# A change to a kernel

A Trainium2 kernel in raw Bass. Each change is traced through the code before it is run; then its result is given, and at the end why.

## The inputs

From the reference program:

~~~python
kernel_name = 'mk_dlrm_tower_d1_rec_r8_cd48e0'
~~~

The reference program's inputs, by name, type and shape:

~~~text
r_dense_features: float32 [512, 128]
ids: int32 [512, 26]
tbl_0: float32 [12500, 128]
tbl_1: float32 [125000, 128]
tbl_2: float32 [1250, 128]
tbl_3: float32 [1000, 128]
tbl_4: float32 [1250, 128]
tbl_5: float32 [12500, 128]
tbl_6: float32 [1000, 128]
tbl_7: float32 [1000, 128]
tbl_8: float32 [12500, 128]
tbl_9: float32 [1250, 128]
tbl_10: float32 [1250, 128]
tbl_11: float32 [12500, 128]
tbl_12: float32 [1250, 128]
tbl_13: float32 [1000, 128]
tbl_14: float32 [1000, 128]
tbl_15: float32 [1000, 128]
tbl_16: float32 [1250, 128]
tbl_17: float32 [1000, 128]
tbl_18: float32 [12500, 128]
tbl_19: float32 [12500, 128]
tbl_20: float32 [1250, 128]
tbl_21: float32 [12500, 128]
tbl_22: float32 [1250, 128]
tbl_23: float32 [12500, 128]
tbl_24: float32 [1000, 128]
tbl_25: float32 [1250, 128]
W_top1: float32 [607, 512]
b_top1: float32 [512]
W_top2: float32 [512, 256]
b_top2: float32 [256]
W_top3: float32 [256, 1]
~~~

## The kernel

This version passes the check below.

~~~python
from contextlib import ExitStack
import concourse.bass as bass
import numpy as np
from concourse import mybir
ALU = mybir.AluOpType
ACT = mybir.ActivationFunctionType
F32 = mybir.dt.float32
BF16 = mybir.dt.bfloat16
F16 = mybir.dt.float16
I32 = mybir.dt.int32
U32 = mybir.dt.uint32
P = 128
D = 128
BATCH = 512
TILES = BATCH // P
N_TABLES = 26
HOT_TABLES = [3, 6, 7, 13, 14, 15, 17, 24]
N_HOT = len(HOT_TABLES)
MIXED = N_HOT - 1
MIXED_FROM = 1
GATHERED = [HOT_TABLES[MIXED]] + [t for t in range(N_TABLES) if t not in HOT_TABLES]
N_GATHERED = len(GATHERED)
SLOTS = N_TABLES + 1
FIRST_GATHERED = 1 + MIXED
SLOT_FEATURE = [0] + [1 + t for t in HOT_TABLES[:MIXED]] + [1 + t for t in GATHERED]
HOT_ROWS = 1000
HOT_CHUNKS = 8
HOT_PARTS = HOT_ROWS // HOT_CHUNKS
HALF_TABLE = HOT_CHUNKS * D // 2
SIDE = SLOTS - 1
QUADS = 4
QUAD = 32
GROUPS = P // QUADS
UNITS = 2
UNIT_GROUPS = GROUPS // UNITS
LAST = TILES - 1
def pair_blocks():
    blocks, first = [], 0
    while first < SIDE:
        end = min(SIDE, first + P // (SIDE - first))
        blocks.append((first, end))
        first = end
    return blocks
BLOCKS = pair_blocks()
CHUNKS = len(BLOCKS)
BLOCK_ROWS = [(end - first) * (SIDE - first) for first, end in BLOCKS]
H1, H2 = 512, 256
WARM_UP = 11
H1_TILES, H2_TILES = H1 // P, H2 // P
SET = 4
SET_OF = [(i, min(i + SET, N_GATHERED)) for i in range(0, N_GATHERED, SET)]
SETS = len(SET_OF)
ORDER = [
    ("hot", 0), ("hot", 1), ("turn", 0, 0), ("hot", 2), ("turn", 0, 1), ("hot", 3), ("turn", 0, 2), ("hot", 4),
    ("turn", 0, 3), ("turn", 0, 4), ("hot", 5), ("turn", 1, 0), ("turn", 1, 1), ("hot", 6), ("turn", 1, 2),
    ("gram", 0, 0), ("gram", 0, 1), ("hot", 7), ("turn", 1, 3), ("turn", 1, 4), ("dense", 0), ("gram", 1, 0),
    ("gram", 1, 1), ("turn", 2, 0), ("turn", 2, 1), ("mlp1", 0), ("turn", 2, 2), ("turn", 2, 3), ("mlp2", 0),
    ("turn", 2, 4), ("dense", 1), ("gram", 2, 0), ("gram", 2, 1), ("mlp1", 1), ("turn", 3, 0), ("turn", 3, 1),
    ("mlp2", 1), ("dense", 2), ("turn", 3, 2), ("mlp1", 2), ("turn", 3, 3), ("turn", 3, 4), ("dense", 3),
    ("gram", 3, 0), ("gram", 3, 1), ("mlp3", 0), ("mlp2", 2), ("mlp1", 3), ("mlp2", 3), ("mlp3", 1),
]
def hot_from(i):
    return MIXED_FROM * P if i == MIXED else 0
def tables_of(t, q):
    first, end = SET_OF[q]
    return (max(first, 1), end) if t >= MIXED_FROM else (first, end)
def dve_turns(at):
    return at > SETS and at % 2 == 1
def pair_row(a, b):
    a, b = min(a, b), max(a, b)
    return D + a * (SLOTS - 1) - a * (a - 1) // 2 + (b - a - 1)
def build(nc, dense_t, ids, hot_ids, tables, hot_tables, w1_pairs, w1_dense, w2, w3, b1, b2, ident, hot_row, y):
    with ExitStack() as ctx:
        def sb(name, shape, dt):
            return ctx.enter_context(nc.sbuf_tensor(name, shape, dt))
        def psum(name, shape, dt=F32):
            return ctx.enter_context(nc.psum_tensor(name, shape, dt))
        def sem(name):
            return ctx.enter_context(nc.semaphore(name))
        vec = sb("vec", [P, BATCH, SLOTS], F32)
        rows = sb("rows", [P, 2, N_GATHERED, D], F32)
        ids_sb = sb("ids_sb", [P, TILES, N_GATHERED], I32)
        hot_ids_sb = sb("hot_ids_sb", [HOT_PARTS, 2, BATCH], I32)
        hot_ids_f = sb("hot_ids_f", [HOT_PARTS, 2, BATCH], F16)
        one_hot = sb("one_hot", [HOT_PARTS, 2, HOT_CHUNKS, BATCH], BF16)
        table = sb("table", [HOT_PARTS, 3, HOT_CHUNKS * D], F32)
        rest1 = sb("rest1", [HOT_PARTS, 2, HOT_CHUNKS * D], F32)
        rest2 = sb("rest2", [HOT_PARTS, 2, HOT_CHUNKS * D], F32)
        gram_sb = sb("gram_sb", [SIDE, 2, SIDE, P], F32)
        pair = sb("pair", [P, 2, CHUNKS, P], F32)
        warm = sb("warm", [P, BATCH], BF16)
        dense_sb = sb("dense_sb", [P, BATCH], F32)
        w1p = sb("w1p", [P, CHUNKS, H1], F32)
        w1d = sb("w1d", [P, 2, H1], F32)
        w1s = w1d[:, 0, :]
        w2_sb = sb("w2_sb", [P, H1_TILES, H2], F32)
        small = sb("small", [P, H2_TILES + H1_TILES + H2_TILES], F32)
        w3_sb = small[:, 0:H2_TILES]
        b1_sb = small[:, H2_TILES:H2_TILES + H1_TILES]
        b2_sb = small[:, H2_TILES + H1_TILES:]
        ident_sb = sb("ident_sb", [P, P], F32)
        hot_row_sb = sb("hot_row_sb", [P, HOT_CHUNKS], F32)
        h1_sb = sb("h1_sb", [P, 2, H1_TILES, P], F32)
        h2_sb = sb("h2_sb", [P, H2_TILES, 2, P], F32)
        y_sb = sb("y_sb", [1, BATCH], F32)
        turn_ps = psum("turn_ps", [P, 2, 512])
        hot_ps = psum("hot_ps", [P, 2, BATCH])
        gram_ps = psum("gram_ps", [P, 2, 512])
        h1_ps = psum("h1_ps", [P, 2, 512])
        ids_in = sem("ids_in")
        hot_ids_in = [sem(f"hot_ids_in{i}") for i in range(N_HOT)]
        table_in = [sem(f"table_in{i}") for i in range(N_HOT)]
        hot_row_in = sem("hot_row_in")
        ident_in = sem("ident_in")
        dense_in = sem("dense_in")
        w1d_in = sem("w1d_in")
        w1p_in = sem("w1p_in")
        pairs_in = [[sem(f"pairs_in{t}_{c}") for c in range(CHUNKS)] for t in range(TILES)]
        mlp_in = sem("mlp_in")
        rows_in = [[sem(f"rows_in{t}_{q}") for q in range(SETS)] for t in range(TILES)]
        warm_set = sem("warm_set")
        dense_set = sem("dense_set")
        w1_summed = sem("w1_summed")
        ids_cast = sem("ids_cast")
        hot_ready = sem("hot_ready")
        rest1_ready = sem("rest1_ready")
        rest2_ready = sem("rest2_ready")
        hot_done = sem("hot_done")
        hot_out = sem("hot_out")
        turn_done = sem("turn_done")
        act_turned = sem("act_turned")
        dve_turned = sem("dve_turned")
        gram_done = sem("gram_done")
        act_pairs = sem("act_pairs")
        dve_pairs = sem("dve_pairs")
        h1_low_done = sem("h1_low_done")
        h1_high_done = sem("h1_high_done")
        act_h1 = sem("act_h1")
        dve_h1 = sem("dve_h1")
        h2_low_done = sem("h2_low_done")
        h2_high_done = sem("h2_high_done")
        act_h2 = sem("act_h2")
        dve_h2 = sem("dve_h2")
        mlp3_done = sem("mlp3_done")
        y_set = sem("y_set")
        y_stored = sem("y_stored")
        def sample_slots(t):
            return vec[:, t * P:(t + 1) * P, :].rearrange("d (j g) s -> d j g s", j=QUADS)
        def h1_tile(m):
            return h1_ps[:, m // 2, (m % 2) * P:(m % 2 + 1) * P]
        def h2_tile(m):
            return hot_ps[:, m, 0:P]
        y_row = hot_ps[0:1, 0, P:3 * P]
        def gram_slot(t, u):
            return (t * UNITS + u) % 2
        def turned(engine, n, of=None):
            if of is None or not dve_turns(of):
                engine.wait_ge(act_turned, sum(not dve_turns(i) for i in range(n)))
            if of is None or dve_turns(of):
                if any(dve_turns(i) for i in range(n)):
                    engine.wait_ge(dve_turned, sum(dve_turns(i) for i in range(n)))
        def turn_copy(copy, t, q):
            first, end = tables_of(t, q)
            return copy(vec[:, t * P:(t + 1) * P, FIRST_GATHERED + first:FIRST_GATHERED + end],
                        turn_ps[:, (t * SETS + q) % 2, 0:(end - first) * P].rearrange("d (n b) -> d b n", b=P))
        def pairs_moved(engine, t):
            for c in range(CHUNKS):
                engine.wait_ge(pairs_in[t][c], 16)
        def gram_copy(copy, t, u, j):
            src = gram_ps[QUAD * j:QUAD * j + SIDE, gram_slot(t, u), 0:UNIT_GROUPS * SIDE]
            at = j * GROUPS + u * UNIT_GROUPS
            return copy(gram_sb[:, t % 2, :, at:at + UNIT_GROUPS], src.rearrange("f (g r) -> f r g", r=SIDE))
        block = ctx.enter_context(nc.Block())
        @block.sync
        def _(sp):
            sp.dma_start(ids_sb[:, :, :], ids).then_inc(ids_in, 16)
            for i in range(N_HOT):
                if i >= 2:
                    sp.wait_ge(ids_cast, i - 1)
                sp.dma_start(hot_ids_sb[:, i % 2, :], hot_ids[i].partition_broadcast(HOT_PARTS)
                             ).then_inc(hot_ids_in[i], 16)
                if i >= 3:
                    sp.wait_ge(hot_done, i - 2)
                    sp.wait_ge(rest1_ready, 2 * (i - 2))
                sp.dma_start(table[:, i % 3, :], hot_tables[i].rearrange("(p c) d -> p (c d)", c=HOT_CHUNKS)
                             ).then_inc(table_in[i], 16)
                if i == 0:
                    sp.dma_start(ident_sb[:, :], ident).then_inc(ident_in, 16)
                if i == 2:
                    sp.dma_start(dense_sb[:, :], dense_t).then_inc(dense_in, 16)
                    sp.dma_start(w1d[:, :, :], w1_dense).then_inc(w1d_in, 16)
                    sp.dma_start(w1p[:, :, :], w1_pairs).then_inc(w1p_in, 16)
                    sp.dma_start(w2_sb[:, :, :], w2.rearrange("(c p) m -> p c m", p=P)).then_inc(mlp_in, 16)
                    sp.dma_start(small[:, 0:H2_TILES], w3).then_inc(mlp_in, 16)
                    sp.dma_start(small[:, H2_TILES:H2_TILES + H1_TILES], b1).then_inc(mlp_in, 16)
                    sp.dma_start(small[:, H2_TILES + H1_TILES:], b2).then_inc(mlp_in, 16)
            for t in range(TILES):
                sp.wait_ge(act_pairs, UNITS * (t + 1))
                sp.wait_ge(dve_pairs, UNITS * (t + 1))
                if t >= 2:
                    sp.wait_ge(h1_high_done, t - 1)
                for c, (first, end) in enumerate(BLOCKS):
                    sp.dma_start(pair[0:BLOCK_ROWS[c], t % 2, c, :], gram_sb[first:end, t % 2, first:SIDE, :]
                                 ).then_inc(pairs_in[t][c], 16)
            sp.wait_ge(y_set, TILES // 2)
            sp.dma_start(y, y_sb[:, :]).then_inc(y_stored, 16)
            sp.wait_ge(y_stored, 16)
        @block.gpsimd
        def _(pool):
            pool.wait_ge(ids_in, 16)
            for t in range(TILES):
                for q in range(SETS):
                    first, end = tables_of(t, q)
                    if t >= 2:
                        pool.wait_ge(turn_done, (t - 2) * SETS + q + 1)
                    for n in range(first, end):
                        pool.indirect_dma_start(
                            rows[:, t % 2, n, :], None, tables[n],
                            bass.IndirectOffsetOnAxis(ids_sb[:, t, n:n + 1].bitcast(U32), 0),
                        ).then_inc(rows_in[t][q], 16)
        @block.tensor
        def _(pe):
            def hot(i):
                start = hot_from(i)
                pe.wait_ge(table_in[i], 16)
                if i >= 2:
                    pe.wait_ge(hot_out, i - 1)
                parts = [table[:, i % 3], rest1[:, i % 2], rest2[:, i % 2]]
                ready = [None, rest1_ready, rest2_ready]
                for n in range(3):
                    high = parts[n].bitcast(BF16).rearrange("p (c d h) -> p c d h", d=D, h=2)[:, :, :, 1]
                    for c in range(HOT_CHUNKS):
                        if n == 0:
                            pe.wait_ge(hot_ready, i * HOT_CHUNKS + c + 1)
                        elif c * D % HALF_TABLE == 0:
                            pe.wait_ge(ready[n], 2 * i + c * D // HALF_TABLE + 1)
                        mm = pe.matmul(hot_ps[:, i % 2, start:], high[:, c, :], one_hot[:, i % 2, c, start:],
                                       start=(n == 0 and c == 0), stop=(n == 2 and c == HOT_CHUNKS - 1))
                mm.then_inc(hot_done, 1)
            def turn(t, q):
                first, end = tables_of(t, q)
                at = t * SETS + q
                if at == 0:
                    pe.wait_ge(ident_in, 16)
                pe.wait_ge(rows_in[t][q], 16 * (end - first))
                if at >= 2:
                    turned(pe, at - 1, at - 2)
                for n in range(first, end):
                    mm = pe.transpose(turn_ps[:, at % 2, (n - first) * P:(n - first + 1) * P], rows[:, t % 2, n, :],
                                      ident_sb[:, :])
                mm.then_inc(turn_done, 1)
            def grams_read(n):
                pe.wait_ge(act_pairs, n)
                pe.wait_ge(dve_pairs, n)
            def gram(t, u):
                turned(pe, (t + 1) * SETS)
                if t == 0:
                    pe.wait_ge(hot_out, MIXED)
                    pe.wait_ge(dense_set, 1)
                else:
                    grams_read(UNITS * (t - 1) + u + 1)
                if t == MIXED_FROM:
                    pe.wait_ge(hot_out, N_HOT)
                of = sample_slots(t)
                for g in range(UNIT_GROUPS):
                    for j in range(QUADS):
                        own = of[:, j, u * UNIT_GROUPS + g, :]
                        mm = pe.matmul(gram_ps[QUAD * j:QUAD * j + SIDE, gram_slot(t, u), g * SIDE:(g + 1) * SIDE],
                                       own[:, 0:SIDE], own[:, 1:SLOTS], start=True, stop=True)
                mm.then_inc(gram_done, 1)
            def dense(t):
                if t == 0:
                    pe.wait_ge(w1_summed, 1)
                else:
                    pe.wait_ge(act_h1, t)
                    pe.wait_ge(dve_h1, t)
                for m in range(H1_TILES):
                    pe.matmul(h1_tile(m), w1s[:, m * P:(m + 1) * P], dense_sb[:, t * P:(t + 1) * P],
                              start=(m % 2 == 0), stop=False, skip_group_check=True)
            def mlp1(t):
                if t == 0:
                    pe.wait_ge(w1p_in, 16)
                def add(m, c):
                    k = BLOCK_ROWS[c]
                    return pe.matmul(h1_tile(m), w1p[0:k, c, m * P:(m + 1) * P], pair[0:k, t % 2, c, :],
                                     start=False, stop=(c == CHUNKS - 1), skip_group_check=True)
                for c in range(CHUNKS - 2):
                    pe.wait_ge(pairs_in[t][c], 16)
                    for m in range(H1_TILES):
                        add(m, c)
                pe.wait_ge(pairs_in[t][CHUNKS - 2], 16)
                pe.wait_ge(pairs_in[t][CHUNKS - 1], 16)
                for m in range(H1_TILES):
                    add(m, CHUNKS - 2)
                    mm = add(m, CHUNKS - 1)
                    if m == 1:
                        mm.then_inc(h1_low_done, 1)
                mm.then_inc(h1_high_done, 1)
            def mlp2(t):
                if t == 0:
                    pe.wait_ge(mlp_in, 64)
                else:
                    pe.wait_ge(act_h2, t)
                    pe.wait_ge(dve_h2, t)
                    if t >= 2:
                        pe.wait_ge(y_set, t // 2)
                def add(m, c):
                    return pe.matmul(h2_tile(m), w2_sb[:, c, m * P:(m + 1) * P],
                                     h1_sb[:, t % 2, c, :], start=(c == 0), stop=(c == H1_TILES - 1))
                pe.wait_ge(act_h1, t + 1)
                for c in (0, 1):
                    add(0, c)
                    add(1, c)
                pe.wait_ge(dve_h1, t + 1)
                add(0, 2)
                add(0, 3).then_inc(h2_low_done, 1)
                add(1, 2)
                add(1, 3).then_inc(h2_high_done, 1)
            def mlp3(p):
                def add(c):
                    return pe.matmul(y_row, w3_sb[:, c:c + 1], h2_sb[:, c, :, :],
                                     start=(c == 0), stop=(c == H2_TILES - 1))
                pe.wait_ge(act_h2, 2 * (p + 1))
                add(0)
                pe.wait_ge(dve_h2, 2 * (p + 1))
                add(1).then_inc(mlp3_done, 1)
            def keep(n, hots, t):
                pe.wait_ge(hot_out, hots)
                if t:
                    pe.wait_ge(dve_h2, t)
                for _ in range(n):
                    pe.matmul(hot_ps[:, 1, 0:256], warm[:, 0:P], warm[:, 0:256], start=True, stop=True)
            pe.wait_ge(warm_set, 1)
            for _ in range(WARM_UP):
                pe.matmul(hot_ps[:, 1, :], warm[:, 0:P], warm[:, :], start=True, stop=True)
            steps = {"hot": hot, "turn": turn, "gram": gram, "dense": dense, "keep": keep, "mlp1": mlp1,
                     "mlp2": mlp2, "mlp3": mlp3}
            for name, *args in ORDER:
                steps[name](*args)
        @block.scalar
        def _(act):
            act.dma_start(hot_row_sb[:, :], hot_row).then_inc(hot_row_in, 16)
            def hot(i):
                act.wait_ge(hot_done, i + 1)
                act.copy(vec[:, hot_from(i):, 1 + i], hot_ps[:, i % 2, hot_from(i):]).then_inc(hot_out, 1)
            def turn(t, q):
                at = t * SETS + q
                if not dve_turns(at):
                    act.wait_ge(turn_done, at + 1)
                    turn_copy(act.copy, t, q).then_inc(act_turned, 1)
            def gram(t, u):
                act.wait_ge(gram_done, t * UNITS + u + 1)
                if t >= 2:
                    pairs_moved(act, t - 2)
                for j in (0, 1):
                    last = gram_copy(act.copy, t, u, j)
                last.then_inc(act_pairs, 1)
            def mlp1(t):
                act.wait_ge(h1_low_done, t + 1)
                if t == 0:
                    act.wait_ge(mlp_in, 64)
                if t >= 2:
                    act.wait_ge(h2_high_done, t - 1)
                for m in (0, 1):
                    last = act.activation(h1_sb[:, t % 2, m, :], h1_tile(m), ACT.Relu, bias=b1_sb[:, m:m + 1])
                last.then_inc(act_h1, 1)
            def dense(t):
                pass
            def keep(n, hots, t):
                pass
            def mlp2(t):
                act.wait_ge(h2_low_done, t + 1)
                if t >= 2:
                    act.wait_ge(mlp3_done, t // 2)
                act.activation(h2_sb[:, 0, t % 2, :], h2_tile(0), ACT.Relu, bias=b2_sb[:, 0:1]).then_inc(act_h2, 1)
            def mlp3(p):
                act.wait_ge(mlp3_done, p + 1)
                act.copy(y_sb[:, 2 * p * P:2 * (p + 1) * P], y_row).then_inc(y_set, 1)
            steps = {"hot": hot, "turn": turn, "gram": gram, "dense": dense, "keep": keep, "mlp1": mlp1,
                     "mlp2": mlp2, "mlp3": mlp3}
            for name, *args in ORDER:
                steps[name](*args)
        @block.vector
        def _(dve):
            def prepare_hot(i):
                start = hot_from(i)
                if i == 0:
                    dve.wait_ge(hot_row_in, 16)
                dve.wait_ge(hot_ids_in[i], 16)
                if i >= 2:
                    dve.wait_ge(hot_done, i - 1)
                dve.tensor_copy(hot_ids_f[:, i % 2, start:], hot_ids_sb[:, i % 2, start:]).then_inc(ids_cast, 1)
                dve.wait_ge(ids_cast, i + 1)
                for c in range(HOT_CHUNKS):
                    dve.tensor_scalar(one_hot[:, i % 2, c, start:], hot_ids_f[:, i % 2, start:],
                                      hot_row_sb[0:HOT_PARTS, c:c + 1], None, ALU.is_equal).then_inc(hot_ready, 1)
                dve.wait_ge(table_in[i], 16)
                for h in range(2):
                    half = table[:, i % 3, h * HALF_TABLE:(h + 1) * HALF_TABLE]
                    dve.tensor_tensor(rest1[:, i % 2, h * HALF_TABLE:(h + 1) * HALF_TABLE], half, high_half(half),
                                      ALU.subtract).then_inc(rest1_ready, 1)
                for h in range(2):
                    dve.wait_ge(rest1_ready, 2 * i + h + 1)
                    half = rest1[:, i % 2, h * HALF_TABLE:(h + 1) * HALF_TABLE]
                    dve.tensor_tensor(rest2[:, i % 2, h * HALF_TABLE:(h + 1) * HALF_TABLE], half, high_half(half),
                                      ALU.subtract).then_inc(rest2_ready, 1)
            def high_half(x):
                return x.bitcast(BF16).rearrange("p (n h) -> p n h", h=2)[:, :, 1]
            def hot(i):
                if i + 2 < N_HOT:
                    prepare_hot(i + 2)
                if i == 1:
                    dve.wait_ge(dense_in, 16)
                    dve.tensor_copy(vec[:, :, 0], dense_sb[:, :]).then_inc(dense_set, 1)
                    dve.wait_ge(w1d_in, 16)
                    dve.tensor_tensor(w1s[:, :], w1d[:, 0, :], w1d[:, 1, :], ALU.add).then_inc(w1_summed, 1)
            def turn(t, q):
                at = t * SETS + q
                if dve_turns(at):
                    dve.wait_ge(turn_done, at + 1)
                    turn_copy(dve.tensor_copy, t, q).then_inc(dve_turned, 1)
            def gram(t, u):
                dve.wait_ge(gram_done, t * UNITS + u + 1)
                if t >= 2:
                    pairs_moved(dve, t - 2)
                for j in (2, 3):
                    last = gram_copy(dve.tensor_copy, t, u, j)
                last.then_inc(dve_pairs, 1)
            def mlp1(t):
                dve.wait_ge(h1_high_done, t + 1)
                if t == 0:
                    dve.wait_ge(mlp_in, 64)
                if t >= 2:
                    dve.wait_ge(h2_high_done, t - 1)
                for m in (2, 3):
                    last = dve.tensor_scalar(h1_sb[:, t % 2, m, :], h1_tile(m), b1_sb[:, m:m + 1], 0.0,
                                             ALU.add, ALU.max)
                last.then_inc(dve_h1, 1)
            def dense(t):
                pass
            def keep(n, hots, t):
                pass
            def mlp2(t):
                dve.wait_ge(h2_high_done, t + 1)
                if t >= 2:
                    dve.wait_ge(mlp3_done, t // 2)
                dve.tensor_scalar(h2_sb[:, 1, t % 2, :], h2_tile(1), b2_sb[:, 1:2], 0.0,
                                  ALU.add, ALU.max).then_inc(dve_h2, 1)
            def mlp3(p):
                pass
            dve.memset(warm[:, :], 0.0).then_inc(warm_set, 1)
            prepare_hot(0)
            prepare_hot(1)
            steps = {"hot": hot, "turn": turn, "gram": gram, "dense": dense, "keep": keep, "mlp1": mlp1,
                     "mlp2": mlp2, "mlp3": mlp3}
            for name, *args in ORDER:
                steps[name](*args)
def kernel(**inputs):
    import concourse.bacc as bacc
    from concourse.bass_utils import run_bass_kernel_spmd
    a = {k: np.asarray(v) for k, v in inputs.items()}
    w1 = a["W_top1"]
    w1_pairs = np.zeros((P, CHUNKS, H1), np.float32)
    for c, (first, end) in enumerate(BLOCKS):
        for left in range(first, end):
            for right in range(left, SIDE):
                w1_pairs[(left - first) * (SIDE - first) + right - first, c] = w1[
                    pair_row(SLOT_FEATURE[left], SLOT_FEATURE[right + 1])]
    ids = a["ids"].reshape(TILES, P, N_TABLES)
    arrays = {
        "dense_t": a["r_dense_features"].T,
        "ids": ids[:, :, GATHERED].transpose(1, 0, 2),
        "hot_ids": a["ids"][:, HOT_TABLES].T,
        "w1_pairs": w1_pairs,
        "w1_dense": np.stack([w1[0:D], w1[-D:]], axis=1),
        "w2": a["W_top2"],
        "w3": a["W_top3"].reshape(H2_TILES, P).T,
        "b1": a["b_top1"].reshape(H1_TILES, P).T,
        "b2": a["b_top2"].reshape(H2_TILES, P).T,
        "ident": np.eye(P, dtype=np.float32),
        "hot_row": np.arange(P * HOT_CHUNKS, dtype=np.float32).reshape(P, HOT_CHUNKS),
    }
    arrays |= {f"tbl_{t}": a[f"tbl_{t}"] for t in range(N_TABLES)}
    arrays = {k: np.ascontiguousarray(v) for k, v in arrays.items()}
    nc = bacc.Bacc("TRN2", target_bir_lowering=False, num_devices=1)
    aps = {k: nc.dram_tensor(k, v.shape, mybir.dt.from_np(v.dtype), kind="ExternalInput").ap()
           for k, v in arrays.items()}
    y = nc.dram_tensor("y", (BATCH, 1), F32, kind="ExternalOutput").ap()
    build(nc, aps["dense_t"], aps["ids"], aps["hot_ids"], [aps[f"tbl_{t}"] for t in GATHERED],
          [aps[f"tbl_{t}"] for t in HOT_TABLES], aps["w1_pairs"], aps["w1_dense"], aps["w2"], aps["w3"],
          aps["b1"], aps["b2"], aps["ident"], aps["hot_row"], y.rearrange("b o -> o b"))
    r = run_bass_kernel_spmd(nc, [arrays], core_ids=[0])
    return r.results[0]["y"]
~~~

## The check

Each version is built for the chip and then run in the instruction-level simulator with its race detector on. The run must end, and the outputs must be finite and agree with the reference within bounds. A version can fail by a data race, a semaphore race, a deadlock, NaN or inf, wrong values, a read of memory that it has not written, or a refusal by the build. The simulator fills memory that was never written with NaN and refuses most reads of bytes that still belong to an earlier tile.

## Change 1, to the kernel above

~~~diff
--- before.py
+++ after.py
@@ -16,13 +16,11 @@
 N_TABLES = 26
 HOT_TABLES = [3, 6, 7, 13, 14, 15, 17, 24]
 N_HOT = len(HOT_TABLES)
-MIXED = N_HOT - 1
-MIXED_FROM = 1
-GATHERED = [HOT_TABLES[MIXED]] + [t for t in range(N_TABLES) if t not in HOT_TABLES]
+GATHERED = [t for t in range(N_TABLES) if t not in HOT_TABLES]
 N_GATHERED = len(GATHERED)
 SLOTS = N_TABLES + 1
-FIRST_GATHERED = 1 + MIXED
-SLOT_FEATURE = [0] + [1 + t for t in HOT_TABLES[:MIXED]] + [1 + t for t in GATHERED]
+FIRST_GATHERED = 1 + N_HOT
+SLOT_FEATURE = [0] + [1 + t for t in HOT_TABLES] + [1 + t for t in GATHERED]
 HOT_ROWS = 1000
 HOT_CHUNKS = 8
 HOT_PARTS = HOT_ROWS // HOT_CHUNKS
@@ -33,37 +31,34 @@
 GROUPS = P // QUADS
 UNITS = 2
 UNIT_GROUPS = GROUPS // UNITS
-LAST = TILES - 1
-def pair_blocks():
-    blocks, first = [], 0
-    while first < SIDE:
-        end = min(SIDE, first + P // (SIDE - first))
-        blocks.append((first, end))
-        first = end
-    return blocks
-BLOCKS = pair_blocks()
-CHUNKS = len(BLOCKS)
-BLOCK_ROWS = [(end - first) * (SIDE - first) for first, end in BLOCKS]
+CHUNK_BLOCKS = [[(4, 9), (20, 23)], [(0, 4), (14, 16)], [(9, 12), (12, 14), (16, 20), (23, 26)]]
+CHUNKS = len(CHUNK_BLOCKS)
+BLOCKS = []
+for _chunk, _blocks in enumerate(CHUNK_BLOCKS):
+    _row = 0
+    for _first, _end in _blocks:
+        BLOCKS.append((_chunk, _row, _first, _end))
+        _row += (_end - _first) * (SIDE - _first)
+    assert _row == P
+SP_LAST_BLOCKS, POOL_LAST_BLOCKS = BLOCKS[:4], BLOCKS[4:]
+assert sorted(left for _, _, first, end in BLOCKS for left in range(first, end)) == list(range(SIDE))
 H1, H2 = 512, 256
 WARM_UP = 11
 H1_TILES, H2_TILES = H1 // P, H2 // P
+RESULTS = [(0, TILES - 1), (TILES - 1, TILES)]
 SET = 4
 SET_OF = [(i, min(i + SET, N_GATHERED)) for i in range(0, N_GATHERED, SET)]
 SETS = len(SET_OF)
 ORDER = [
     ("hot", 0), ("hot", 1), ("turn", 0, 0), ("hot", 2), ("turn", 0, 1), ("hot", 3), ("turn", 0, 2), ("hot", 4),
     ("turn", 0, 3), ("turn", 0, 4), ("hot", 5), ("turn", 1, 0), ("turn", 1, 1), ("hot", 6), ("turn", 1, 2),
-    ("gram", 0, 0), ("gram", 0, 1), ("hot", 7), ("turn", 1, 3), ("turn", 1, 4), ("dense", 0), ("gram", 1, 0),
-    ("gram", 1, 1), ("turn", 2, 0), ("turn", 2, 1), ("mlp1", 0), ("turn", 2, 2), ("turn", 2, 3), ("mlp2", 0),
-    ("turn", 2, 4), ("dense", 1), ("gram", 2, 0), ("gram", 2, 1), ("mlp1", 1), ("turn", 3, 0), ("turn", 3, 1),
-    ("mlp2", 1), ("dense", 2), ("turn", 3, 2), ("mlp1", 2), ("turn", 3, 3), ("turn", 3, 4), ("dense", 3),
-    ("gram", 3, 0), ("gram", 3, 1), ("mlp3", 0), ("mlp2", 2), ("mlp1", 3), ("mlp2", 3), ("mlp3", 1),
+    ("turn", 1, 3), ("hot", 7), ("turn", 1, 4), ("turn", 2, 0), ("gram", 0, 0), ("gram", 0, 1), ("gram", 1, 0),
+    ("gram", 1, 1), ("turn", 2, 1), ("turn", 2, 2), ("turn", 2, 3), ("turn", 2, 4), ("dense", 0),
+    ("gram", 2, 0), ("gram", 2, 1), ("mlp1", 0), ("turn", 3, 0), ("mlp2", 0), ("turn", 3, 1), ("dense", 1),
+    ("mlp1", 1), ("turn", 3, 2), ("dense", 2), ("mlp1", 2), ("turn", 3, 3), ("turn", 3, 4), ("dense", 3),
+    ("gram", 3, 0), ("gram", 3, 1), ("mlp2", 1), ("mlp2", 2), ("mlp3", 0), ("mlp1", 3), ("mlp2", 3),
+    ("mlp3", 1),
 ]
-def hot_from(i):
-    return MIXED_FROM * P if i == MIXED else 0
-def tables_of(t, q):
-    first, end = SET_OF[q]
-    return (max(first, 1), end) if t >= MIXED_FROM else (first, end)
 def dve_turns(at):
     return at > SETS and at % 2 == 1
 def pair_row(a, b):
@@ -101,7 +96,7 @@
         ident_sb = sb("ident_sb", [P, P], F32)
         hot_row_sb = sb("hot_row_sb", [P, HOT_CHUNKS], F32)
         h1_sb = sb("h1_sb", [P, 2, H1_TILES, P], F32)
-        h2_sb = sb("h2_sb", [P, H2_TILES, 2, P], F32)
+        h2_sb = sb("h2_sb", [P, H2_TILES, TILES, P], F32)
         y_sb = sb("y_sb", [1, BATCH], F32)
         turn_ps = psum("turn_ps", [P, 2, 512])
         hot_ps = psum("hot_ps", [P, 2, BATCH])
@@ -150,7 +145,9 @@
             return h1_ps[:, m // 2, (m % 2) * P:(m % 2 + 1) * P]
         def h2_tile(m):
             return hot_ps[:, m, 0:P]
-        y_row = hot_ps[0:1, 0, P:3 * P]
+        def y_row(p):
+            first, end = RESULTS[p]
+            return hot_ps[0:1, 0, P:(1 + end - first) * P]
         def gram_slot(t, u):
             return (t * UNITS + u) % 2
         def turned(engine, n, of=None):
@@ -160,12 +157,20 @@
                 if any(dve_turns(i) for i in range(n)):
                     engine.wait_ge(dve_turned, sum(dve_turns(i) for i in range(n)))
         def turn_copy(copy, t, q):
-            first, end = tables_of(t, q)
+            first, end = SET_OF[q]
             return copy(vec[:, t * P:(t + 1) * P, FIRST_GATHERED + first:FIRST_GATHERED + end],
                         turn_ps[:, (t * SETS + q) % 2, 0:(end - first) * P].rearrange("d (n b) -> d b n", b=P))
         def pairs_moved(engine, t):
             for c in range(CHUNKS):
-                engine.wait_ge(pairs_in[t][c], 16)
+                engine.wait_ge(pairs_in[t][c], 16 * len(CHUNK_BLOCKS[c]))
+        def move_pairs(engine, t, blocks):
+            engine.wait_ge(act_pairs, UNITS * (t + 1))
+            engine.wait_ge(dve_pairs, UNITS * (t + 1))
+            if t >= 2:
+                engine.wait_ge(h1_high_done, t - 1)
+            for c, row, first, end in blocks:
+                engine.dma_start(pair[row:row + (end - first) * (SIDE - first), t % 2, c, :],
+                                 gram_sb[first:end, t % 2, first:SIDE, :]).then_inc(pairs_in[t][c], 16)
         def gram_copy(copy, t, u, j):
             src = gram_ps[QUAD * j:QUAD * j + SIDE, gram_slot(t, u), 0:UNIT_GROUPS * SIDE]
             at = j * GROUPS + u * UNIT_GROUPS
@@ -195,22 +200,15 @@
                     sp.dma_start(small[:, H2_TILES:H2_TILES + H1_TILES], b1).then_inc(mlp_in, 16)
                     sp.dma_start(small[:, H2_TILES + H1_TILES:], b2).then_inc(mlp_in, 16)
             for t in range(TILES):
-                sp.wait_ge(act_pairs, UNITS * (t + 1))
-                sp.wait_ge(dve_pairs, UNITS * (t + 1))
-                if t >= 2:
-                    sp.wait_ge(h1_high_done, t - 1)
-                for c, (first, end) in enumerate(BLOCKS):
-                    sp.dma_start(pair[0:BLOCK_ROWS[c], t % 2, c, :], gram_sb[first:end, t % 2, first:SIDE, :]
-                                 ).then_inc(pairs_in[t][c], 16)
-            sp.wait_ge(y_set, TILES // 2)
+                move_pairs(sp, t, BLOCKS if t < TILES - 1 else SP_LAST_BLOCKS)
+            sp.wait_ge(y_set, len(RESULTS))
             sp.dma_start(y, y_sb[:, :]).then_inc(y_stored, 16)
             sp.wait_ge(y_stored, 16)
         @block.gpsimd
         def _(pool):
             pool.wait_ge(ids_in, 16)
             for t in range(TILES):
-                for q in range(SETS):
-                    first, end = tables_of(t, q)
+                for q, (first, end) in enumerate(SET_OF):
                     if t >= 2:
                         pool.wait_ge(turn_done, (t - 2) * SETS + q + 1)
                     for n in range(first, end):
@@ -218,10 +216,10 @@
                             rows[:, t % 2, n, :], None, tables[n],
                             bass.IndirectOffsetOnAxis(ids_sb[:, t, n:n + 1].bitcast(U32), 0),
                         ).then_inc(rows_in[t][q], 16)
+            move_pairs(pool, TILES - 1, POOL_LAST_BLOCKS)
         @block.tensor
         def _(pe):
             def hot(i):
-                start = hot_from(i)
                 pe.wait_ge(table_in[i], 16)
                 if i >= 2:
                     pe.wait_ge(hot_out, i - 1)
@@ -234,11 +232,11 @@
                             pe.wait_ge(hot_ready, i * HOT_CHUNKS + c + 1)
                         elif c * D % HALF_TABLE == 0:
                             pe.wait_ge(ready[n], 2 * i + c * D // HALF_TABLE + 1)
-                        mm = pe.matmul(hot_ps[:, i % 2, start:], high[:, c, :], one_hot[:, i % 2, c, start:],
+                        mm = pe.matmul(hot_ps[:, i % 2, :], high[:, c, :], one_hot[:, i % 2, c, :],
                                        start=(n == 0 and c == 0), stop=(n == 2 and c == HOT_CHUNKS - 1))
                 mm.then_inc(hot_done, 1)
             def turn(t, q):
-                first, end = tables_of(t, q)
+                first, end = SET_OF[q]
                 at = t * SETS + q
                 if at == 0:
                     pe.wait_ge(ident_in, 16)
@@ -255,12 +253,10 @@
             def gram(t, u):
                 turned(pe, (t + 1) * SETS)
                 if t == 0:
-                    pe.wait_ge(hot_out, MIXED)
+                    pe.wait_ge(hot_out, N_HOT)
                     pe.wait_ge(dense_set, 1)
                 else:
                     grams_read(UNITS * (t - 1) + u + 1)
-                if t == MIXED_FROM:
-                    pe.wait_ge(hot_out, N_HOT)
                 of = sample_slots(t)
                 for g in range(UNIT_GROUPS):
                     for j in range(QUADS):
@@ -281,18 +277,18 @@
                 if t == 0:
                     pe.wait_ge(w1p_in, 16)
                 def add(m, c):
-                    k = BLOCK_ROWS[c]
-                    return pe.matmul(h1_tile(m), w1p[0:k, c, m * P:(m + 1) * P], pair[0:k, t % 2, c, :],
+                    return pe.matmul(h1_tile(m), w1p[:, c, m * P:(m + 1) * P], pair[:, t % 2, c, :],
                                      start=False, stop=(c == CHUNKS - 1), skip_group_check=True)
-                for c in range(CHUNKS - 2):
-                    pe.wait_ge(pairs_in[t][c], 16)
+                alone = CHUNKS - 1 if t == TILES - 1 else 0
+                for c in range(alone):
+                    pe.wait_ge(pairs_in[t][c], 16 * len(CHUNK_BLOCKS[c]))
                     for m in range(H1_TILES):
                         add(m, c)
-                pe.wait_ge(pairs_in[t][CHUNKS - 2], 16)
-                pe.wait_ge(pairs_in[t][CHUNKS - 1], 16)
+                for c in range(alone, CHUNKS):
+                    pe.wait_ge(pairs_in[t][c], 16 * len(CHUNK_BLOCKS[c]))
                 for m in range(H1_TILES):
-                    add(m, CHUNKS - 2)
-                    mm = add(m, CHUNKS - 1)
+                    for c in range(alone, CHUNKS):
+                        mm = add(m, c)
                     if m == 1:
                         mm.then_inc(h1_low_done, 1)
                 mm.then_inc(h1_high_done, 1)
@@ -302,8 +298,8 @@
                 else:
                     pe.wait_ge(act_h2, t)
                     pe.wait_ge(dve_h2, t)
-                    if t >= 2:
-                        pe.wait_ge(y_set, t // 2)
+                    if t == RESULTS[1][0]:
+                        pe.wait_ge(y_set, 1)
                 def add(m, c):
                     return pe.matmul(h2_tile(m), w2_sb[:, c, m * P:(m + 1) * P],
                                      h1_sb[:, t % 2, c, :], start=(c == 0), stop=(c == H1_TILES - 1))
@@ -317,12 +313,13 @@
                 add(1, 2)
                 add(1, 3).then_inc(h2_high_done, 1)
             def mlp3(p):
+                first, end = RESULTS[p]
                 def add(c):
-                    return pe.matmul(y_row, w3_sb[:, c:c + 1], h2_sb[:, c, :, :],
+                    return pe.matmul(y_row(p), w3_sb[:, c:c + 1], h2_sb[:, c, first:end, :],
                                      start=(c == 0), stop=(c == H2_TILES - 1))
-                pe.wait_ge(act_h2, 2 * (p + 1))
+                pe.wait_ge(act_h2, end)
                 add(0)
-                pe.wait_ge(dve_h2, 2 * (p + 1))
+                pe.wait_ge(dve_h2, end)
                 add(1).then_inc(mlp3_done, 1)
             def keep(n, hots, t):
                 pe.wait_ge(hot_out, hots)
@@ -342,7 +339,7 @@
             act.dma_start(hot_row_sb[:, :], hot_row).then_inc(hot_row_in, 16)
             def hot(i):
                 act.wait_ge(hot_done, i + 1)
-                act.copy(vec[:, hot_from(i):, 1 + i], hot_ps[:, i % 2, hot_from(i):]).then_inc(hot_out, 1)
+                act.copy(vec[:, :, 1 + i], hot_ps[:, i % 2, :]).then_inc(hot_out, 1)
             def turn(t, q):
                 at = t * SETS + q
                 if not dve_turns(at):
@@ -370,12 +367,11 @@
                 pass
             def mlp2(t):
                 act.wait_ge(h2_low_done, t + 1)
-                if t >= 2:
-                    act.wait_ge(mlp3_done, t // 2)
-                act.activation(h2_sb[:, 0, t % 2, :], h2_tile(0), ACT.Relu, bias=b2_sb[:, 0:1]).then_inc(act_h2, 1)
+                act.activation(h2_sb[:, 0, t, :], h2_tile(0), ACT.Relu, bias=b2_sb[:, 0:1]).then_inc(act_h2, 1)
             def mlp3(p):
                 act.wait_ge(mlp3_done, p + 1)
-                act.copy(y_sb[:, 2 * p * P:2 * (p + 1) * P], y_row).then_inc(y_set, 1)
+                first, end = RESULTS[p]
+                act.copy(y_sb[:, first * P:end * P], y_row(p)).then_inc(y_set, 1)
             steps = {"hot": hot, "turn": turn, "gram": gram, "dense": dense, "keep": keep, "mlp1": mlp1,
                      "mlp2": mlp2, "mlp3": mlp3}
             for name, *args in ORDER:
@@ -383,16 +379,15 @@
         @block.vector
         def _(dve):
             def prepare_hot(i):
-                start = hot_from(i)
                 if i == 0:
                     dve.wait_ge(hot_row_in, 16)
                 dve.wait_ge(hot_ids_in[i], 16)
                 if i >= 2:
                     dve.wait_ge(hot_done, i - 1)
-                dve.tensor_copy(hot_ids_f[:, i % 2, start:], hot_ids_sb[:, i % 2, start:]).then_inc(ids_cast, 1)
+                dve.tensor_copy(hot_ids_f[:, i % 2, :], hot_ids_sb[:, i % 2, :]).then_inc(ids_cast, 1)
                 dve.wait_ge(ids_cast, i + 1)
                 for c in range(HOT_CHUNKS):
-                    dve.tensor_scalar(one_hot[:, i % 2, c, start:], hot_ids_f[:, i % 2, start:],
+                    dve.tensor_scalar(one_hot[:, i % 2, c, :], hot_ids_f[:, i % 2, :],
                                       hot_row_sb[0:HOT_PARTS, c:c + 1], None, ALU.is_equal).then_inc(hot_ready, 1)
                 dve.wait_ge(table_in[i], 16)
                 for h in range(2):
@@ -442,9 +437,7 @@
                 pass
             def mlp2(t):
                 dve.wait_ge(h2_high_done, t + 1)
-                if t >= 2:
-                    dve.wait_ge(mlp3_done, t // 2)
-                dve.tensor_scalar(h2_sb[:, 1, t % 2, :], h2_tile(1), b2_sb[:, 1:2], 0.0,
+                dve.tensor_scalar(h2_sb[:, 1, t, :], h2_tile(1), b2_sb[:, 1:2], 0.0,
                                   ALU.add, ALU.max).then_inc(dve_h2, 1)
             def mlp3(p):
                 pass
@@ -461,10 +454,10 @@
     a = {k: np.asarray(v) for k, v in inputs.items()}
     w1 = a["W_top1"]
     w1_pairs = np.zeros((P, CHUNKS, H1), np.float32)
-    for c, (first, end) in enumerate(BLOCKS):
+    for c, row, first, end in BLOCKS:
         for left in range(first, end):
             for right in range(left, SIDE):
-                w1_pairs[(left - first) * (SIDE - first) + right - first, c] = w1[
+                w1_pairs[row + (left - first) * (SIDE - first) + right - first, c] = w1[
                     pair_row(SLOT_FEATURE[left], SLOT_FEATURE[right + 1])]
     ids = a["ids"].reshape(TILES, P, N_TABLES)
     arrays = {
~~~

### Trace

1. The hunks in order.
- Constants: `MIXED`, `MIXED_FROM`, `hot_from`, `tables_of` and `LAST` go. `GATHERED` has 18 tables, `FIRST_GATHERED` is 9, and `SLOT_FEATURE` is rebuilt.
- `CHUNK_BLOCKS` packs 8 blocks into 3 chunks; `BLOCKS` becomes 4-tuples; `RESULTS` is new; `ORDER` is rearranged.
- `h2_sb` gets `TILES` slots. `y_row` becomes a function of p.
- `pairs_moved` and the new `move_pairs` use `pairs_in[t][c]`. SP and Pool split tile 3's moves.
- PE: `hot`, `turn`, `gram` waits, `mlp1`, the `mlp2` wait on `y_set`, and `mlp3` ranges.
- ACT and DVE: full-width hot work, `h2_sb` index t, and the `mlp3_done` waits in `mlp2` gone.
- Host: `w1_pairs` rows gain `row`.

2. Names left behind. Every printed use of `tables_of`, `hot_from`, `BLOCK_ROWS` and bare `y_row` lies in an edited hunk: `turn_copy`, SP, Pool, PE `hot`/`turn`/`mlp1`/`mlp3`, ACT `hot`/`mlp3`, `prepare_hot`. `LAST` has no use. None dangles.

3. Block arithmetic. Chunk 0: 5·22 = 110, 3·6 = 18, sum 128. Chunk 1: 4·26 = 104, 2·12 = 24, sum 128. Chunk 2: 3·17 = 51, 2·14 = 28, 4·10 = 40, 3·3 = 9, sum 128. Both asserts hold, since the lefts cover 0 to 25 once. `mlp1` now reads `pair[:, t % 2, c, :]` over all 128 partitions, and every one of them is written.

4. Do weights match rows? A move flattens `gram_sb[first:end, t % 2, first:SIDE, :]` to row + (left−first)·(SIDE−first) + right−first, the same formula as the host's. Entries with right < left meet zero weights, and their gram values are finite. Slots are 0, hot 1..8, gathered 9..26, as in `SLOT_FEATURE`; `turn_copy` for q=4 writes 9+16 to 9+18 = 27. The values line up.

5. Space. `rows` falls by 1024 B, `pair` by 1024 B, `w1p` by 2048 B; `h2_sb` grows by 2048 B. The total shrinks. PSUM is unchanged at 8 banks.

6. `pairs_in` counts. Several DMAs now share one semaphore. Could a partial count pass a wait? Chunks 0 and 1 receive 32 and chunk 2 receives 64; each wait is for `16 * len(CHUNK_BLOCKS[c])`, the full total. The Trainium skill's page on DMA says intermediate counts show nothing about which bytes landed, and no intermediate count is awaited. At t=3, `BLOCKS[:4]` is exactly chunks 0 and 1 from SP, and `BLOCKS[4:]` is all four blocks of chunk 2 from Pool, so no semaphore mixes queues.

7. Pool's added move. It follows the last gather and waits for `act_pairs` 8, `dve_pairs` 8 and `h1_high_done` 2. The source is complete: units 3,0 and 3,1 from both copiers. The destination slot 1 was last read by `mlp1(1)`, which posts `h1_high_done` 2, and `mlp1(1)` itself waited for the SP writes of tile 1. Both operands are SBUF with matching dtype, a plain copy, legal on this queue. Partition steps are in dim 0 of each access pattern. Pool's gathers for t=3 wait only for turns of t=1, so the move is reachable.

8. SP moves. t=0 and 1 need pair counts 2 and 4. t=2 needs 6 and `h1_high_done` 1; `mlp1(0)` stands after `gram(2,1)` and needs only tile 0's move. t=3 needs 8 and 2; `mlp1(1)` precedes `gram(3,0)`. Does `gram_sb` get overwritten early? Copies at t=2 and 3 wait `pairs_moved(…, t - 2)`, which tiles 0 and 1 satisfy without circularity.

9. Hot path. With `start` gone, PE reads the whole `one_hot` slot, which `prepare_hot` writes whole. ACT writes all 512 samples of slot 8, and `gram(0,0)` waits for `hot_out` 8, after `hot(7)` in `ORDER`. Table loads, ring waits and `rest` counts are unchanged. DVE prepares hot 7 at its `hot(5)`, waiting for `hot_done` 6, issued by PE beforehand.

10. Turn ring. SETS = 5, DVE takes at = 7, 9, ..., 19.
- at=8, `turn(1,3)`, before `hot(7)`: it waits for ACT's copy of 6, already ahead on ACT.
- at=9 waits for DVE's first turn (7), which follows `prepare_hot(7)`, needing nothing later.
- at=10, `turn(2,0)`, now before `gram(0,0)`: it waits for ACT turn 8, count 8 of range(9). ACT passes it before `hot(7)`.
- at=11 waits for DVE count 2, turn 9. Its DVE predecessors are done or only need earlier PE work.
- at=19 waits for DVE count 6, turn 17, before any gram 3 work.
`rows` slots are refilled only after `turn_done` (t−2)·5+q+1, matching the slot read. `turn(2,0)` depends on a gather that needs only `turn(0,0)`. No cycle appears.

11. Gram banks. `gram(1,0)` follows `gram(0,1)` and waits for pair counts 1 before rewriting bank slot 0; `gram(1,1)` waits 2; `gram(2,0)` 3; `gram(3,1)` 6. ACT reads quadrants 0 and 1, DVE 2 and 3, so these two readers of the same bank never meet in one quadrant.

12. h1. `dense(t)` waits for `act_h1` t and `dve_h1` t, and `ORDER` places `mlp1(t-1)` earlier for t=1, 2, 3. `dense(3)` opens groups in `h1_ps`; `mlp2(1)`, `mlp2(2)` and `mlp3(0)` intervene but touch only `hot_ps`. m=1 without start overwrites because m=0 cleared its bank's bits. In `mlp1`, t<3 runs c=0..2 per m; t=3 runs c=0, 1 for all m, then c=2, each once. `h1_low_done` fires after m=1's last chunk, when PE moves to the other bank.

13. `h1_sb` has two slots while `mlp2(1)` is delayed past `mlp1(2)`. Is tile 1's data lost? `mlp1(2)` writes slot 0, last read by `mlp2(0)`, and waits `h2_high_done` 1. `mlp1(3)` writes slot 1 and waits 2, posted by `mlp2(1)`, which precedes it. Data survives.

14. `h2_sb` waits removed. The deleted `mlp3_done` waits guarded a two-slot ring; index t of 4 is written once each, so no reuse remains to guard.

15. `y_row` in bank 0. p=0: columns 128 to 512, 384 fp32, ending exactly at the bank. The moving operand `h2_sb[:, c, 0:3, :]` is 384 wide, matching. `mlp3(0)` waits `act_h2` 3, so ACT has left bank 0; DVE reads only bank 1, and `dve_h2` 3 covers c=1's data. `mlp2(3)` then waits `y_set` 1 before writing bank 0. ACT's order puts `mlp3(0)` before `mlp1(3)`, and PE issued the result already, so this wait is met. Could `mlp2(1)` or `mlp2(2)` need `y_set`? No y copy precedes them. p=1: 128 columns after `act_h2` 4 and `dve_h2` 4; y slices 0:384 and 384:512 fill `y_sb`, and SP waits `y_set` 2.

16. Weighing. Nothing traced reaches a failure. The riskiest new access is Pool's write of tile 3's chunk 2 into `pair` slot 1; it is closed by `engine.wait_ge(h1_high_done, t - 1)` before it and by PE's `16 * len(CHUNK_BLOCKS[c])` wait of 64 after it. Next is PE's rewrite of the widened `y_row` bank, closed by `pe.wait_ge(y_set, 1)`. The forecast is a pass.

Verdict before the run: it passes the check (chance of passing: 92 in 100).

### Result

The version passed the check.

## Why change 1 passed

A near version failed with a semaphore race:

~~~text
SemaphoreRace: SP (I-131) increments semaphore 133:pairs_in3_2 from 48 to 64 and is not ordered after Pool (I-1831)'s wait for it >= 48, which can be met by Pool (I-367) (incremented it to 16), Pool (I-368) (incremented it to 32), Pool (I-369) (incremented it to 48) and also by Pool (I-368) (incremented it to 32), Pool (I-369) (incremented it to 48) and this update: on hardware the wait may pass after either.
~~~

From that version to this one:

~~~diff
--- before.py
+++ after.py
@@ -41,5 +41,5 @@
         _row += (_end - _first) * (SIDE - _first)
     assert _row == P
-SP_LAST_BLOCKS, POOL_LAST_BLOCKS = BLOCKS[:5], BLOCKS[5:]
+SP_LAST_BLOCKS, POOL_LAST_BLOCKS = BLOCKS[:4], BLOCKS[4:]
 assert sorted(left for _, _, first, end in BLOCKS for left in range(first, end)) == list(range(SIDE))
 H1, H2 = 512, 256
~~~

The easiest place to break was the split of tile 3's moves between two queues. `SP_LAST_BLOCKS, POOL_LAST_BLOCKS = BLOCKS[:4], BLOCKS[4:]` cuts at a chunk edge. SP issues both blocks of chunk 0 and both of chunk 1, and Pool issues all four of chunk 2. So `pairs_in[3][2]` is raised to 64 by Pool alone, and `pairs_in[3][0]` and `pairs_in[3][1]` to 32 by SP alone.

The near version used `BLOCKS[:5], BLOCKS[5:]`. The block (9, 12) of chunk 2 then went to SP and three blocks stayed with Pool. The message shows this: Pool's I-367, I-368 and I-369 reach 48, and SP's I-131 adds the fourth 16. Pool's I-1831 waits for >= 48, which two of Pool's increments plus SP's could also meet. PE's wait for 64, the full total, is not the one named.

No printed Pool line waits on `pairs_in`, so I-1831 is likely a closing wait for Pool's own DMAs, added by the builder. The message shows the rule at work: an increment that a wait does not count, but that could stand in for one that it counts, must be ordered after that wait or after the increments that it counts, and SP's is ordered after neither. The skill page on DMA likewise warns that DMAs sharing a semaphore can fill each other's count.

The buffers stay guarded by `engine.wait_ge(h1_high_done, t - 1)` and PE's `16 * len(CHUNK_BLOCKS[c])`.

The trace in hindsight. Step 6 decided it: `BLOCKS[:4]` is exactly chunks 0 and 1, and "no semaphore mixes queues". That is the property the near version broke. The step recorded it as a fact and did not say that a mix would fail even with PE waiting for the full 64; step 16 ranked the `pair` slot 1 write as riskiest instead. The pass settles, for the simulator, the doubts about the turn ring, the delayed `mlp2(1)` and the wider `y_row`; a chip was not run. No step rested on left-out lines.

To carry over. When a change splits DMAs that share semaphores between two issuing engines, list for each semaphore which queue makes every increment. A split inside one semaphore's group can race with a wait for one queue's share, even where the consumer waits for the full total.
